# A change to a kernel

A Trainium2 kernel in raw Bass. Each change is traced through the code before it is run; then its result is given, and at the end why.

## The inputs

From the reference program:

~~~python
kernel_name = 'mk_decoder_postln_d4_seqx_r4_c4b520'
~~~

The reference program's inputs, by name, type and shape:

~~~text
x: float32 [8, 256, 256]
ctx_1024: float32 [8, 77, 256]
L0_attn_qkv_w: float32 [256, 768]
L0_attn_qkv_b: float32 [768]
L0_attn_w1_write: float32 [256, 64]
L0_attn_w2_write: float32 [256, 64]
L0_attn_w1_read: float32 [256, 64]
L0_attn_w2_read: float32 [256, 64]
L0_attn_kv_geo_w: float32 [256, 512]
L0_attn_out_w: float32 [256, 256]
L0_attn_out_b: float32 [256]
L0_attn_kv_gate: float32 []
L0_attn_mem_scale: float32 [16]
L0_attn_decay_logits: float32 [16]
L0_xattn_ln1_w: float32 [256]
L0_xattn_ln1_b: float32 [256]
L0_xattn_ln2_w: float32 [256]
L0_xattn_ln2_b: float32 [256]
L0_xattn_Wq: float32 [256, 1024]
L0_xattn_Wkv: float32 [256, 2048]
L0_xattn_Wo: float32 [1024, 256]
L0_ffn_router_w: float32 [256, 8]
L0_ffn_w1: float32 [8, 256, 256]
L0_ffn_w2: float32 [8, 256, 256]
L0_ffn_shared_gate_up: float32 [256, 512]
L0_ffn_shared_down: float32 [256, 256]
L0_ffn_shared_gate_w: float32 [256, 1]
L1_attn_Wq: float32 [256, 256]
L1_attn_bq: float32 [256]
L1_attn_Wk: float32 [256, 256]
L1_attn_bk: float32 [256]
L1_attn_Wv: float32 [256, 256]
L1_attn_bv: float32 [256]
L1_xattn_ln1_g: float32 [256]
L1_xattn_ln1_b: float32 [256]
L1_xattn_ln2_g: float32 [256]
L1_xattn_ln2_b: float32 [256]
L1_xattn_Wq: float32 [256, 1024]
L1_xattn_Wkv: float32 [256, 2048]
L1_xattn_Wo: float32 [1024, 256]
L1_ffn_expert_sel: float32 [16, 256]
L1_ffn_keys: float32 [16, 256, 64]
L1_ffn_values: float32 [16, 64, 256]
L1_ffn_route_scale: float32 [1]
L2_attn_Wq_w: float32 [256, 256]
L2_attn_Wq_b: float32 [256]
L2_attn_Wk_w: float32 [256, 256]
L2_attn_Wk_b: float32 [256]
L2_attn_Wv_w: float32 [256, 256]
L2_attn_Wv_b: float32 [256]
L2_attn_Wo_w: float32 [256, 256]
L2_attn_Wo_b: float32 [256]
L2_xattn_Wq: float32 [256, 256]
L2_xattn_bq: float32 [256]
L2_xattn_Wk: float32 [256, 256]
L2_xattn_bk: float32 [256]
L2_xattn_Wv: float32 [256, 256]
L2_xattn_bv: float32 [256]
L2_xattn_Wp: float32 [256, 256]
L2_xattn_bp: float32 [256]
L2_ffn_rhs: float32 [256, 256]
L3_attn_W_in: float32 [1024, 256]
L3_attn_b_in: float32 [1024]
L3_attn_W_gate: float32 [512, 256]
L3_attn_b_gate: float32 [512]
L3_attn_W_out: float32 [256, 512]
L3_attn_b_out: float32 [256]
L3_attn_A_log: float32 [512, 16]
L3_attn_B_mat: float32 [512, 16]
L3_attn_C_mat: float32 [512, 16]
L3_attn_D_vec: float32 [512]
L3_xattn_Wq: float32 [256, 256]
L3_xattn_bq: float32 [256]
L3_xattn_Wk: float32 [256, 256]
L3_xattn_bk: float32 [256]
L3_xattn_Wv: float32 [256, 256]
L3_xattn_bv: float32 [256]
L3_xattn_Wo: float32 [256, 256]
L3_xattn_bo: float32 [256]
L3_ffn_gate_w: float32 [256, 8]
L3_ffn_w1: float32 [8, 256, 1024]
L3_ffn_w2: float32 [8, 1024, 256]
~~~

## The kernel

This version passes the check below. Parts that the changes do not touch are left out, as marked.

~~~python
from collections import namedtuple
from contextlib import ExitStack
import numpy as np
import concourse.bass as bass
from concourse import mybir
F32 = mybir.dt.float32
BF16 = mybir.dt.bfloat16
I32 = mybir.dt.int32
U32 = mybir.dt.uint32
ALU = mybir.AluOpType
ACT = mybir.ActivationFunctionType
AX = mybir.AxisListType
P = 128
B = 8
T = 256
D = 256
C = D // P
TT = T // P
# ... lines 19 to 24 left out
EPS = 1e-5
MASKED = -1e30
BANK = 512
W_COLS = 9984
DH16 = D // H
HB = 64
# ... lines 31 to 35 left out
INT8_MAX = 127.0
ROUND = 1.5 * 2.0 ** 23
# ... lines 38 to 47 left out
    at, out = 0, {}
# ... lines 49 to 52 left out
CONST = columns([("ident", 128), ("causal", 128), ("causal_t", 128), ("block", 128), ("tri", 128), ("ones", 128),
                 ("steps", 256), ("past", 256), ("iota", 16), ("neg_half", 16), ("half", 64), ("row", 1),
                 ("head", HT), ("line_head", H), ("even", 1), ("odd", 1), ("sel", 3 * H)])
# ... lines 56 to 62 left out
PACK = [
    columns([("wq", C * D), ("bq", C), ("nat", C * 1024), ("nat_b", 512), ("write1", C * 192), ("write2", C * 192),
             ("read", C * 384), ("wo", C * D), ("bo", D), ("mem_scale", H), ("decay", H), ("kv_gate", 1), ("decay_rows", 3)]),
    columns(_XATT),
    columns([("w1", 8 * C * 256), ("w2", 8 * C * 256), ("gate_up", C * 512), ("down", C * 256), ("router", C * LOGITS)]),
    columns(_MHA),
# ... lines 69 to 77 left out
def part(image, table, name, chunks=None):
    at, n = table[name]
    v = image[:, at:at + n]
    return v.rearrange("p (c n) -> p c n", c=chunks) if chunks else v
def tail_dve(nc, S, dve, meanwhile=None):
    for tt in range(TT):
        nc.vector.bn_stats(S.bst[:, tt, :], S.ysb[:, tt, :])
    dve.drain()
    for tt in range(TT):
        last = nc.vector.bn_aggr(S.mv[:, tt, :], S.bst[:, tt, :])
# ... lines 88 to 94 left out
    for tt in range(TT):
        last = nc.vector.tensor_scalar(S.yn[:, tt, :], S.ysb[:, tt, :], S.mv[:, tt, 0:1], S.rstd[:, tt:tt + 1],
                                       ALU.subtract, ALU.mult)
# ... lines 98 to 104 left out
    nc.gpsimd.tensor_tensor(S.rstd[:], S.rstd[:], part(S.const, CONST, "neg_half")[:, 0:TT], ALU.pow)\
        .then_inc(S.ln_rstd, 1)
def tail_pool(nc, S, pool, b):
    pool_rstd(nc, S, pool)
    pool.wait_ge(S.yn_ready_pool, 1)
    pool.sem_inc(S.yn_ready_pool, -1)
    nc.gpsimd.tensor_copy(S.x_nat[:, bass.ds(b * TT, TT), :], S.yn[:]).then_inc(S.yn_free, 1)
def tail_pe(nc, S, pe, slot):
    pe.wait_ge(S.yn_ready_pe, 1)
    pe.sem_inc(S.yn_ready_pe, -1)
    for c in range(C):
        for tt in range(TT):
            last = nc.tensor.transpose(S.O[:, slot, (c * TT + tt) * P:(c * TT + tt + 1) * P],
                                       S.yn[:, tt, c * P:(c + 1) * P], S.ident)
    last.then_inc(S.yt_full, 1)
def tail_act(nc, S, act, slot, b):
    act.wait_ge(S.yt_full, 1)
    act.sem_inc(S.yt_full, -1)
    act.sem_inc(S.yn_free, 1)
    nc.scalar.activation(S.x_t[:, :, bass.ds(b * T, T)],
                         S.O[:, slot, :].rearrange("p (c t) -> p c t", c=C), ACT.Copy).then_inc(S.o_free[slot], 1)
def pool_residual(nc, S, pool, b, bias=None):
# ... lines 127 to 132 left out
        for tt in range(TT):
            last = nc.gpsimd.tensor_tensor(S.xres[:, tt, :], S.x_nat[:, bass.ds(b * TT + tt, 1), :].rearrange("p a d -> p (a d)"), bias, ALU.add)
        last.then_inc(S.xres_ready, 1)
def dve_output(nc, S, dve, slot, meanwhile=None):
# ... lines 137 to 161 left out
def settle(engine, mark, total):
    engine.wait_ge(mark, total)
    engine.sem_inc(mark, -total)
def cross16(nc, S, k, scale):
    W, TB, M = S.arena[k % 2], PACK[k], S.marks
# ... lines 167 to 169 left out
        def sb(name, shape, dt=F32):
            return ctx.enter_context(nc.sbuf_tensor(f"{name}_{k}", shape, dt))
        v2 = W[:, used:used + B * H * 32].rearrange("p (b h m) -> p b h m", b=B, h=H)
        k_pad = W[:, used + B * H * 32:used + B * H * 32 + 4 * NK].rearrange("p (c n) -> p c n", c=4)
        prob_t = sb("prob_t", [P, C, 4, 2, T])
# ... lines 175 to 181 left out
        ysb = sb("ysb_own", [P, 2, TT, D])
        bst = sb("bst_own", [P, 2, TT, 6])
        mv = sb("mv_own", [P, 2, TT, 2])
        rstd = sb("rstd_own", [P, 2, TT])
        ones2 = sb("ones2", [P, 2, 32])
# ... lines 187 to 294 left out
            def output(b):
                pe.wait_ge(M.attn_ready, b + 1)
                if 1 <= b < B - 1:
                    pe.wait_ge(M.xt_done, b)
                y = S_y if b < B - 1 else S_q
                for tt in range(TT):
                    for t in range(C):
                        last = nc.tensor.matmul(y[:, tt * D:(tt + 1) * D], attn_t[:, b % 2, t, tt * P:(tt + 1) * P], wo[:, t, :],
                                                start=(t == 0), stop=(t == C - 1))
                last.then_inc(M.y_full, 1)
            def transposed(b):
                pe.wait_ge(M.yn_ready, b + 1)
                y = S_y if b < B - 1 else S_q
                for c in range(C):
                    for tt in range(TT):
                        last = nc.tensor.transpose(y[:, (c * TT + tt) * P:(c * TT + tt + 1) * P],
                                                   S.x_nat[:, b * TT + tt, c * P:(c + 1) * P], S.ident)
                last.then_inc(M.yt_full, 1)
# ... lines 313 to 376 left out
            def transposed(b):
                act.wait_ge(M.yt_full, b + 1)
                y = S_y if b < B - 1 else S_q
                nc.scalar.activation(S.x_t[:, :, b * T:(b + 1) * T], y.rearrange("p (c t) -> p c t", c=C), ACT.Copy)\
                    .then_inc(M.xt_done, 1)
# ... lines 382 to 431 left out
            def normalised(b):
                dve.wait_ge(M.rstd_ready, b + 1)
                for tt in range(TT):
                    last = nc.vector.tensor_scalar(S.x_nat[:, b * TT + tt, :], ysb[:, b % 2, tt, :], mv[:, b % 2, tt, 0:1],
                                                   rstd[:, b % 2, tt:tt + 1], ALU.subtract, ALU.mult)
                last.then_inc(M.yn_ready, 1)
# ... lines 438 to 474 left out
            def residual(b):
                for tt in range(TT):
                    last = nc.gpsimd.tensor_tensor(xres[:, b % 2, tt, :], S.x_nat[:, b * TT + tt, :], bo, ALU.add)
                last.then_inc(M.xres_ready, 1)
# ... lines 479 to 486 left out
                nc.gpsimd.tensor_tensor(rstd[:, b % 2, :], rstd[:, b % 2, :], part(S.const, CONST, "neg_half")[:, 0:TT], ALU.pow)\
# ... lines 488 to 491 left out
def causal16(nc, S, k, scale):
    W, TB, M = S.arena[k % 2], PACK[k], S.marks
    used = sum(n for _, n in TB.values())
    with ExitStack() as ctx:
        def sb(name, shape, dt=F32):
            return ctx.enter_context(nc.sbuf_tensor(f"{name}_{k}", shape, dt))
        q_pad = W[:, used:used + 3 * 4 * T].rearrange("p (b c n) -> p b c n", b=3, c=4)
        k_pad = W[:, used + 12 * T:used + 24 * T].rearrange("p (b c n) -> p b c n", b=3, c=4)
        prob_t = sb("prob_t", [P, 3, 4 * BANK])
# ... lines 501 to 507 left out
        ysb = sb("ysb_own", [P, 2, TT, D])
        bst = sb("bst_own", [P, 2, TT, 6])
        mv = sb("mv_own", [P, 2, TT, 2])
        rstd = sb("rstd_own", [P, 2, TT])
        ones2 = sb("ones2", [P, 2, 32])
# ... lines 513 to 543 left out
        def _(pe):
# ... lines 545 to 570 left out
            def scores(b, f):
# ... lines 572 to 589 left out
                for j in range(4):
                    last = nc.tensor.matmul(bank(j).rearrange("p (m n) -> p m n", m=m)[:, :, n - P:n], S.ident_b,
                                            causal.unsqueeze(1).to_broadcast([P, m, P]), start=False, stop=True,
                                            skip_group_check=True)
# ... lines 594 to 603 left out
            def scores_t(b, f):
# ... lines 605 to 612 left out
                for i, c in enumerate(range(4) if f == 2 else (2 * f, 2 * f + 1)):
                    for j in range(4):
                        nc.tensor.matmul(bank(j)[:, i * n:(i + 1) * n], k_pad[32 * j:32 * j + 17, b % 3, c, kt * P:(kt + 1) * P],
                                         q_pad[32 * j:32 * j + 17, b % 3, c, kt * P:T], start=(i == 0), stop=False,
                                         skip_group_check=True)
                m = BANK // n
                for j in range(4):
                    last = nc.tensor.matmul(bank(j).rearrange("p (m n) -> p m n", m=m)[:, :, 0:P], S.ident_b,
                                            causal_t.unsqueeze(1).to_broadcast([P, m, P]), start=False, stop=True,
                                            skip_group_check=True)
                last.then_inc(M.st_full, 1)
            def product(b, t, kt):
# ... lines 625 to 643 left out
            def output(b):
# ... lines 645 to 655 left out
            def transposed(b):
                pe.wait_ge(M.yn_ready, b + 1)
                if b + 4 < B:
                    pe.wait_ge(M.v_sb, b + 5)
                y = S_y if b < B - 1 else S_q
                for c in range(C):
                    for tt in range(TT):
                        last = nc.tensor.transpose(y[:, (c * TT + tt) * P:(c * TT + tt + 1) * P],
                                                   S.x_nat[:, b * TT + tt, c * P:(c + 1) * P], S.ident)
                last.then_inc(M.yt_full, 1)
# ... lines 666 to 758 left out
            def transposed(b):
                act.wait_ge(M.yt_full, b + 1)
                y = S_y if b < B - 1 else S_q
                nc.scalar.activation(S.x_t[:, :, b * T:(b + 1) * T], y.rearrange("p (c t) -> p c t", c=C), ACT.Copy)\
                    .then_inc(M.xt_done, 1)
# ... lines 764 to 789 left out
        def _(dve):
# ... lines 791 to 813 left out
            def residual(b):
# ... lines 815 to 826 left out
            def normalised(b):
                dve.wait_ge(M.rstd_ready, b + 1)
                for tt in range(TT):
                    last = nc.vector.tensor_scalar(S.x_nat[:, b * TT + tt, :], ysb[:, b % 2, tt, :], mv[:, b % 2, tt, 0:1],
                                                   rstd[:, b % 2, tt:tt + 1], ALU.subtract, ALU.mult)
                last.then_inc(M.yn_ready, 1)
# ... lines 833 to 861 left out
        def _(pool):
            bo = part(W, TB, "bo")
            def residual(b):
                for tt in range(TT):
                    last = nc.gpsimd.tensor_tensor(xres[:, b % 2, tt, :], S.x_nat[:, b * TT + tt, :], bo, ALU.add)
                last.then_inc(M.xres_ready, 1)
# ... lines 868 to 876 left out
                nc.gpsimd.tensor_tensor(rstd[:, b % 2, :], rstd[:, b % 2, :], part(S.const, CONST, "neg_half")[:, 0:TT], ALU.pow)\
# ... lines 878 to 881 left out
def block16(nc, S, k, scale):
    W, TB, M = S.arena[k % 2], PACK[k], S.marks
    used = sum(n for _, n in TB.values())
    with ExitStack() as ctx:
        def sb(name, shape, dt=F32):
            return ctx.enter_context(nc.sbuf_tensor(f"{name}_{k}", shape, dt))
        q_pad = W[:, used:used + 3 * 4 * T].rearrange("p (b c n) -> p b c n", b=3, c=4)
        k_pad = W[:, used + 12 * T:used + 24 * T].rearrange("p (b c n) -> p b c n", b=3, c=4)
        prob_t = sb("prob_t", [P, 4, TT, 4, HB])
# ... lines 891 to 896 left out
        ones2 = sb("ones2", [P, 2, 32])
# ... lines 898 to 924 left out
        def _(pe):
            wq, wk, wv = (part(W, TB, name, C) for name in ("wq", "wk", "wv"))
            def queries(b):
                pe.wait_ge(M.k_sb, b + 1)
# ... lines 929 to 932 left out
                last.then_inc(M.q_full, 1)
            def keys(b):
                if b >= 1:
                    pe.wait_ge(M.q_sb, b)
# ... lines 937 to 940 left out
                last.then_inc(M.k_full, 1)
# ... lines 942 to 965 left out
            def scores_t(b):
# ... lines 967 to 971 left out
                for qt in range(TT):
                    for c in range(4):
                        for blk in range(2):
                            at = slice(qt * P + blk * HB, qt * P + (blk + 1) * HB)
                            for j in range(4):
                                last = nc.tensor.matmul(bank(j)[blk * HB:(blk + 1) * HB, (qt * 4 + c) * HB:(qt * 4 + c + 1) * HB],
# ... lines 978 to 980 left out
            def maxima_transposed(b):
                pe.wait_ge(M.max_done, b + 1)
                if b >= 4:
                    pe.wait_ge(M.xt_done, b - 3)
                elif b == 3:
                    pe.wait_ge(M.y_read, 1)
                else:
                    pe.wait_ge(M.v_sb, b + 1)
                for qt in range(TT):
                    last = nc.tensor.transpose(S_y[0:H, qt * P:(qt + 1) * P], neg_max[:, qt, :], S.ident)
                last.then_inc(M.neg_full, 1)
            def product(b):
                pe.wait_ge(M.exp_done, b + 1)
                pe.wait_ge(M.v_sb, b + 1)
                if b >= 1:
                    pe.wait_ge(M.attn_ready, b)
                for t in range(C):
                    for qt in range(TT):
                        at = (t * TT + qt) * HB
                        for s in range(2):
                            for blk in range(2):
                                keys_of = slice(blk * HB, (blk + 1) * HB)
                                for j in range(4):
                                    nc.tensor.matmul(S.O[32 * j:32 * j + 32, blk, at:at + HB],
# ... lines 1005 to 1020 stand in the diff
                if b + 3 < B:
                    pe.wait_ge(M.v_sb, b + 4)
                else:
                    pe.wait_ge(M.neg_sb, B)
                    pe.wait_ge(M.xt_done, b - 1)
                for tt in range(TT):
                    for t in range(C):
                        last = nc.tensor.transpose(S_y[:, (tt * C + t) * P:(tt * C + t + 1) * P],
                                                   attn_t[:, b % 2, t, tt * P:(tt + 1) * P], S.ident)
                last.then_inc(M.y_full, 1)
            def transposed(b):
                pe.wait_ge(M.yn_ready, b + 1)
                if b + 1 < B:
                    pe.wait_ge(M.y_read, b + 2)
                else:
                    pe.wait_ge(M.xt_done, b)
                for c in range(C):
                    for tt in range(TT):
                        last = nc.tensor.transpose(S_y[:, (c * TT + tt) * P:(c * TT + tt + 1) * P],
                                                   S.x_nat[:, b * TT + tt, c * P:(c + 1) * P], S.ident)
                last.then_inc(M.yt_full, 1)
# ... lines 1042 to 1083 left out
        def _(act):
            bk_even, bk_odd = part(W, TB, "bk_even"), part(W, TB, "bk_odd")
            even, odd = part(S.const, CONST, "even"), part(S.const, CONST, "odd")
            def keys(b):
                act.wait_ge(M.k_full, b + 1)
# ... lines 1089 to 1095 left out
                last.then_inc(M.k_sb, 1)
            def queries(b):
                act.wait_ge(M.q_full, b + 1)
# ... lines 1099 to 1101 left out
                last.then_inc(M.q_sb, 1)
# ... lines 1103 to 1106 left out
            def maxima(b):
                act.wait_ge(M.neg_full, b + 1)
                nc.scalar.activation(neg_t[:], S_y[0:H, 0:T], ACT.Copy).then_inc(M.neg_sb, 1)
            def transposed(b):
                act.wait_ge(M.yt_full, b + 1)
                nc.scalar.activation(S.x_t[:, :, b * T:(b + 1) * T], S_y.rearrange("p (c t) -> p c t", c=C), ACT.Copy)\
                    .then_inc(M.xt_done, 1)
# ... lines 1114 to 1134 left out
        def _(dve):
# ... lines 1136 to 1161 left out
            def residual(b):
# ... lines 1163 to 1173 left out
            def normalised(b):
                dve.wait_ge(M.rstd_ready, b + 1)
                for tt in range(TT):
                    last = nc.vector.tensor_scalar(S.x_nat[:, b * TT + tt, :], S.ysb[:, tt, :], S.mv[:, tt, 0:1],
                                                   S.rstd[:, tt:tt + 1], ALU.subtract, ALU.mult)
                last.then_inc(M.yn_ready, 1)
# ... lines 1180 to 1210 left out
                nc.gpsimd.tensor_tensor(S.rstd[:], S.rstd[:], part(S.const, CONST, "neg_half")[:, 0:TT], ALU.pow)\
# ... lines 1212 to 1215 left out
def geometry16(nc, S, k, scale):
    W, TB, M = S.arena[k % 2], PACK[k], S.marks
# ... lines 1218 to 1222 left out
        at = [(i, name) for i in range(-AHEAD, B + 4) for name, of in jobs.items() if 0 <= i + of < B]
# ... lines 1224 to 1227 left out
    with ExitStack() as ctx:
        def sb(name, shape, dt=F32):
            return ctx.enter_context(nc.sbuf_tensor(f"{name}_{k}", shape, dt))
# ... lines 1231 to 1249 left out
        prob_t = sb("prob_t", [P, 3, 4 * BANK])
# ... lines 1251 to 1259 left out
        ysb = sb("ysb_own", [P, 2, TT, D])
        bst = sb("bst_own", [P, 2, TT, 6])
        mv = sb("mv_own", [P, 2, TT, 2])
        rstd = sb("rstd_own", [P, 2, TT])
        ones2 = sb("ones2", [P, 2, 32])
# ... lines 1265 to 1297 left out
        def _(pe):
# ... lines 1299 to 1387 left out
            def scores(b, f):
# ... lines 1389 to 1406 left out
                for j in range(4):
                    last = nc.tensor.matmul(bank(j).rearrange("p (m n) -> p m n", m=m)[:, :, n - P:n], S.ident_b,
                                            causal.unsqueeze(1).to_broadcast([P, m, P]), start=False, stop=True,
                                            skip_group_check=True)
# ... lines 1411 to 1417 left out
            def scores_t(b, f):
# ... lines 1419 to 1426 left out
                for i, c in enumerate(range(4) if f == 2 else (2 * f, 2 * f + 1)):
                    for j in range(4):
                        nc.tensor.matmul(bank(j)[:, i * n:(i + 1) * n], k_pad[32 * j:32 * j + 17, b % 3, c, kt * P:(kt + 1) * P],
                                         q_pad[32 * j:32 * j + 17, b % 3, c, kt * P:T], start=(i == 0), stop=False,
                                         skip_group_check=True)
                m = BANK // n
                for j in range(4):
                    last = nc.tensor.matmul(bank(j).rearrange("p (m n) -> p m n", m=m)[:, :, 0:P], S.ident_b,
                                            causal_t.unsqueeze(1).to_broadcast([P, m, P]), start=False, stop=True,
                                            skip_group_check=True)
# ... lines 1437 to 1469 left out
            def transposed(b):
                pe.wait_ge(M.yn_ready, b + 1)
                if b < B - 1:
                    mixed_free(b + 4, "tail")
                y = S_y if b < B - 1 else S_q
                for c in range(C):
                    for tt in range(TT):
                        last = nc.tensor.transpose(y[:, (c * TT + tt) * P:(c * TT + tt + 1) * P],
                                                   S.x_nat[:, b * TT + tt, c * P:(c + 1) * P], S.ident)
                last.then_inc(M.ya_full, 1)
# ... lines 1480 to 1601 left out
            def transposed(b):
                mixed_full()
                y = S_y if b < B - 1 else S_q
                nc.scalar.activation(S.x_t[:, :, b * T:(b + 1) * T], y.rearrange("p (c t) -> p c t", c=C), ACT.Copy)\
                    .then_inc(M.yb_done, 1)
# ... lines 1607 to 1717 left out
            def normalised(b):
                dve.wait_ge(M.rstd_ready, b + 1)
                for tt in range(TT):
                    last = nc.vector.tensor_scalar(S.x_nat[:, b * TT + tt, :], ysb[:, b % 2, tt, :], mv[:, b % 2, tt, 0:1],
                                                   rstd[:, b % 2, tt:tt + 1], ALU.subtract, ALU.mult)
                last.then_inc(M.yn_ready, 1)
# ... lines 1724 to 1776 left out
            def residual(b):
                for tt in range(TT):
                    last = nc.gpsimd.tensor_tensor(xres[:, b % 2, tt, :], S.x_nat[:, b * TT + tt, :], bo, ALU.add)
                last.then_inc(M.xres_ready, 1)
# ... lines 1781 to 1801 left out
                    nc.gpsimd.tensor_tensor(rstd[:, b % 2, :], rstd[:, b % 2, :], part(S.const, CONST, "neg_half")[:, 0:TT], ALU.pow)\
# ... lines 1803 to 1811 left out
def perceiver(nc, S, k, contexts):
    W, TB, M = S.arena[k % 2], PACK[k], S.marks
# ... lines 1814 to 1831 left out
        at = PERCEIVER_JOBS.index(name)
        return job_at[b, at // 3, at % 3] + 1
    with ExitStack() as ctx:
        def sb(name, shape, dt=F32):
            return ctx.enter_context(nc.sbuf_tensor(f"{name}_{k}", shape, dt))
        q_t = [spare[:, 0:HP * T].rearrange("p (h t) -> p h t", h=HP), sb("q_t", [P, HP, T])[:]]
        at = HP * T
# ... lines 1839 to 1851 left out
        prob_t = sb("prob_t", [P, 2, 2, 3, T])
# ... lines 1853 to 2133 left out
            def normalised(b):
                dve.wait_ge(M.rstd_ready, b + 1)
                for tt in range(TT):
                    last = nc.vector.tensor_scalar(S.x_nat[:, b * TT + tt, :], S.ysb[:, tt, :], S.mv[:, tt, 0:1],
                                                   S.rstd[:, tt:tt + 1], ALU.subtract, ALU.mult)
                last.then_inc(M.yn_ready, 1)
# ... lines 2140 to 2197 left out
        def _(pool):
            neg_half = part(S.const, CONST, "neg_half")
# ... lines 2200 to 2209 left out
            def rstd(b):
# ... lines 2211 to 2246 left out
        last = nc.tensor.transpose(S.O[:, 0, i * P:(i + 1) * P], logits_t[:, i * P:(i + 1) * P], S.ident)
# ... lines 2248 to 2258 left out
    for tt in range(NT):
        nc.vector.max(top[:, tt, :], prob[:, tt, :])
    dve.drain()
    for tt in range(NT):
# ... lines 2263 to 2278 left out
def moe_silu(nc, S, k):
    W, TB = S.arena[k % 2], PACK[k]
    E, FC, NT = 8, 2, B * TT
    with ExitStack() as ctx:
        def sb(name, shape, dt=F32):
            return ctx.enter_context(nc.sbuf_tensor(f"{name}_{k}", shape, dt))
# ... lines 2285 to 2302 left out
        def _(pe):
# ... lines 2304 to 2337 left out
            def tail():
                pe.wait_ge(S.o_free[0], 1)
                pe.sem_inc(S.o_free[0], -1)
                tail_pe(nc, S, pe, 0)
# ... lines 2342 to 2448 left out
def moe_relu(nc, S, k):
    W, TB = S.arena[k % 2], PACK[k]
    E, EH, CHOSEN, NT = 16, 64, 4, B * TT
    HC = E * EH // P
    with ExitStack() as ctx:
        def sb(name, shape, dt=F32):
            return ctx.enter_context(nc.sbuf_tensor(f"{name}_{k}", shape, dt))
# ... lines 2456 to 2474 left out
        def _(pe):
# ... lines 2476 to 2489 left out
            def outputs():
                for tt in range(TT):
                    pe.wait_ge(S.h_ready, 1)
                    pe.sem_inc(S.h_ready, -1)
                    for j in range(2):
# ... lines 2495 to 2498 left out
                        last.then_inc(S.at_full, 1)
# ... lines 2500 to 2511 left out
                last.then_inc(S.y_full, 1)
            def tail():
                pe.wait_ge(S.o_free[1], 1)
                pe.sem_inc(S.o_free[1], -1)
                tail_pe(nc, S, pe, 1)
# ... lines 2517 to 2529 left out
        def _(act):
# ... lines 2531 to 2533 left out
            nc.scalar.activation(prob[:], prob[:], ACT.Exp, scale=-1.0).then_inc(S.p_ready, 1)
            def hidden_transposed():
                for tt in range(TT):
                    for j in range(2):
                        act.wait_ge(S.at_full, 1)
                        act.sem_inc(S.at_full, -1)
                        nc.scalar.activation(hid_t[:, 4 * j:4 * j + 4, tt * P:(tt + 1) * P],
                                             S.T[:, j, :].rearrange("p (c t) -> p c t", c=4), ACT.Copy).then_inc(S.t_free[j], 1)
# ... lines 2542 to 2545 left out
        def _(dve):
            dve.wait_ge(S.weights_ready[k], 16)
            each = [P, NT, E]
            dve.wait_ge(S.q_full, 1)
            dve.sem_inc(S.q_full, -1)
# ... lines 2551 to 2556 left out
            nc.vector.reciprocal(prob[:], prob[:])
            dve.drain()
            dve_top(nc, S, dve, gate, prob, top, index, index_f, pick, CHOSEN, E)
            nc.vector.tensor_reduce(total[:], gate[:], AX.X, ALU.add)
# ... lines 2561 to 2563 left out
            nc.vector.reciprocal(total[:], total[:])
# ... lines 2565 to 2569 left out
            with dve.Fori(0, B) as b:
                for tt in range(TT):
                    dve.wait_ge(S.h_full, 1)
                    dve.sem_inc(S.h_full, -1)
                    if tt == TT - 1:
                        dve.sem_inc(S.xc_free, 1)
                    nc.vector.scalar_tensor_tensor(hid[:, tt, :].rearrange("p (e h) -> p e h", e=E),
                                                   S.R[:, tt, :].rearrange("p (e h) -> p e h", e=E), 0.0,
                                                   gate[:, bass.ds(b * TT + tt, 1), :].rearrange("p a e -> p (a e)").unsqueeze(2).to_broadcast([P, E, EH]),
                                                   ALU.max, ALU.mult).then_inc(S.r_free[tt], 1)
                    dve.drain().then_inc(S.h_ready, 1)
                dve.wait_ge(S.y_full, 1)
                dve.sem_inc(S.y_full, -1)
                nc.vector.tensor_tensor(S.ysb[:], S.O[:, 0, :].rearrange("p (t d) -> p t d", t=TT), S.x_nat[:, bass.ds(b * TT, TT), :], ALU.add)\
                    .then_inc(S.o_free[0], 1)
                dve.drain()
                tail_dve(nc, S, dve)
        @block.gpsimd
        def _(pool):
# ... lines 2589 to 2595 stand in the diff
        rhs_i = sb("rhs_i", [P, C, D])
        rhs_q = sb("rhs_q", [P, C, D], BF16)
        col_scale = sb("col_scale", [P, 2])
# ... lines 2599 to 2713 stand in the diff
    used = sum(n for _, n in TB.values())
    CT, NS, DEEP, HELD, PAIR = 4, 16, 6, 10, 2
    UNITS = B // PAIR * CT
    STEPS = UNITS * NS
    with ExitStack() as ctx:
        def sb(name, shape, dt=F32):
            return ctx.enter_context(nc.sbuf_tensor(f"{name}_{k}", shape, dt))
        decay = W[:, used:used + DEEP * BANK].rearrange("p (s n) -> p s n", s=DEEP)
        top = W_COLS - HELD * BANK
        state = spare[:, top:W_COLS].rearrange("p (s n) -> p s n", s=HELD)
        delta = sb("delta", [P, 2, BANK])
        xp = sb("xp", [P, 2, BANK])
        u = sb("u", [P, 2, BANK])
        gated = sb("gated", [P, 3, BANK])
        odd = sb("odd", [P, BANK])
        neg_a = sb("neg_a", [P, CT, NS])
        bc = sb("bc", [P, CT, NS])
        half_bg = sb("half_bg", [P, CT, 1])
        diag = sb("diag", [P, CT, NS, HB])
        skip = sb("skip", [P, CT, P])
        swap = sb("swap", [P, P])
        halves = sb("halves", [P, HB])
        ysb = sb("ysb_own", [P, 2, TT, D])
# ... lines 2737 to 2744 left out
        def sums(i, a):
            return S.R[:, i % 2, a * BANK:(a + 1) * BANK]
# ... lines 2747 to 2751 left out
        def _(pe):
# ... lines 2753 to 2775 left out
            def summed(i, n):
# ... lines 2777 to 2780 left out
                for a in range(2):
                    for h in range(2):
                        rows, to = slice(h * HB, (h + 1) * HB), (h + a) % 2 * HB
# ... lines 2784 to 2786 left out
            def swapped(i):
                pe.wait_ge(M.odd_sb, i + 1)
                nc.tensor.matmul(sums(i, 0), swap[:], odd[:], start=False, stop=True, skip_group_check=True).then_inc(M.pv_full, 1)
            def output(i):
                g, ct = i // CT, i % CT
                if ct == 0:
                    if g >= 1:
                        pe.wait_ge(M.xt_done, PAIR * g)
# ... lines 2795 to 2799 left out
                for s in range(PAIR):
# ... lines 2801 to 2804 left out
                    if ct == CT - 1:
                        last.then_inc(M.y_full, 1)
            def transposed(b):
                pe.wait_ge(M.yn_ready, b + 1)
                for c in range(C):
                    for tt in range(TT):
                        last = nc.tensor.transpose(S.O[:, b % PAIR, (c * TT + tt) * P:(c * TT + tt + 1) * P],
                                                   S.x_nat[:, b * TT + tt, c * P:(c + 1) * P], S.ident)
                last.then_inc(M.yt_full, 1)
# ... lines 2814 to 2855 left out
        def _(act):
# ... lines 2857 to 2865 left out
            def decays(i, n):
# ... lines 2867 to 2869 left out
                nc.scalar.activation(decay[:, q % DEEP, :].rearrange("p (b t) -> p b t", b=PAIR)[:, :, 1:T],
                                     delta[:, i % 2, :].rearrange("p (b t) -> p b t", b=PAIR)[:, :, 1:T], ACT.Exp,
                                     scale=neg_a[:, i % CT, n:n + 1]).then_inc(M.exp_done, 1)
# ... lines 2873 to 2879 left out
            def transposed(b):
                act.wait_ge(M.yt_full, b + 1)
                nc.scalar.activation(S.x_t[:, :, b * T:(b + 1) * T], S.O[:, b % PAIR, :].rearrange("p (c t) -> p c t", c=C), ACT.Copy)\
                    .then_inc(M.xt_done, 1)
# ... lines 2884 to 2922 left out
        def _(dve):
# ... lines 2924 to 2934 left out
            def product(i):
                dve.wait_ge(M.pv_full, i + 1)
                dve.wait_ge(M.g_done, i + 1)
                nc.vector.scalar_tensor_tensor(gated[:, i % 3, :], gated[:, i % 3, :], 1.0, sums(i, 0), ALU.add, ALU.mult)\
                    .then_inc(M.prod_done, 1)
            def residual(b):
# ... lines 2941 to 2950 left out
            def normalised(b):
                dve.wait_ge(M.rstd_ready, b + 1)
                for tt in range(TT):
                    last = nc.vector.tensor_scalar(S.x_nat[:, b * TT + tt, :], ysb[:, b % 2, tt, :], S.mv[:, tt, 0:1],
                                                   S.rstd[:, tt:tt + 1], ALU.subtract, ALU.mult)
                last.then_inc(M.yn_ready, 1)
# ... lines 2957 to 3001 left out
                nc.gpsimd.tensor_tensor(S.rstd[:], S.rstd[:], part(S.const, CONST, "neg_half")[:, 0:TT], ALU.pow)\
                    .then_inc(M.rstd_ready, 1)
            settle(pool, M.ln_stat, B)
def moe_capacity(nc, S, k, out):
    W, TB = S.arena[k % 2], PACK[k]
# ... lines 3007 to 3013 left out
    with ExitStack() as ctx:
        def sb(name, shape, dt=F32):
            return ctx.enter_context(nc.sbuf_tensor(f"{name}_{k}", shape, dt))
# ... lines 3017 to 3034 left out
        bst = sb("bst", [P, NT, 6])
        mv = sb("mv", [P, NT, 2])
        rstd = sb("rstd", [P, NT])
# ... lines 3038 to 3047 left out
        def _(sp):
# ... lines 3049 to 3051 left out
            def rows(e, s):
                sp.wait_ge(S.xe_free[s], 1)
                sp.sem_inc(S.xe_free[s], -1)
                sp.dma_start(xe[:, s, 0:2, :], S.xe_dram[bass.ds(e * CAP, 2 * P), :].rearrange("(t p) d -> p t d", p=P)).then_inc(S.xe_ready[s], 16)
                sp.dma_start(xe[0:CAP - 2 * P, s, 2, :], S.xe_dram[bass.ds(e * CAP + 2 * P, CAP - 2 * P), :]).then_inc(S.xe_ready[s], 16)
# ... lines 3057 to 3314 left out
            nc.gpsimd.tensor_tensor(rstd[:], rstd[:], part(S.const, CONST, "neg_half"), ALU.pow).then_inc(S.ln_rstd, 1)
class Shared:
    pass
def decoder(nc, dram, layers=range(12)):
    with ExitStack() as ctx:
        S = Shared()
        def sb(name, shape, dt=F32):
            return ctx.enter_context(nc.sbuf_tensor(name, shape, dt))
# ... lines 3323 to 3326 left out
        S.max_ready = sem("max_ready")
        S.p_ready = sem("p_ready")
        S.o_full = sem("o_full")
        S.q_full = sem("q_full")
        S.logits_full = sem("logits_full")
        S.logits_sb = sem("logits_sb")
        S.v_full = sem("v_full")
        S.v_full_act = sem("v_full_act")
        S.h_full = sem("h_full")
        S.h_full_up = sem("h_full_up")
        S.y_full = sem("y_full")
        S.at_full = sem("at_full")
        S.yt_full = sem("yt_full")
        S.ln_stat = sem("ln_stat")
        S.ln_rstd = sem("ln_rstd")
        S.yn_ready_pe = sem("yn_ready_pe")
        S.yn_ready_pool = sem("yn_ready_pool")
        S.yn_free = sem("yn_free")
        S.x_ready = sem("x_ready")
        S.xres_ready = sem("xres_ready")
        S.xres_free = sem("xres_free")
        S.xc_ready = sem("xc_ready")
        S.xc_free = sem("xc_free")
        S.setup_act = sem("setup_act")
        S.setup_dve = sem("setup_dve")
        S.hid_free = sem("hid_free")
        S.h_ready = sem("h_ready")
        S.sg_ready = sem("sg_ready")
        S.sh_ready = sem("sh_ready")
        S.zeros_ready = sem("zeros_ready")
        S.slots_clear = sem("slots_clear")
        S.to_ready = sem("to_ready")
        S.scattered = sem("scattered")
        S.dispatched = sem("dispatched")
        S.combined = sem("combined")
        S.gathered = sems("gathered", 4)
        S.ye_free = sem("ye_free")
        S.ye_ready = sem("ye_ready")
        S.out_stored = sem("out_stored")
        S.r_free = sems("r_free")
# ... lines 3367 to 3537 left out
~~~

## The check

Each version is built for the chip and then run in the instruction-level simulator with its race detector on. The run must end, and the outputs must be finite and agree with the reference within bounds. A version can fail by a data race, a semaphore race, a deadlock, NaN or inf, wrong values, a read of memory that it has not written, or a refusal by the build. The simulator fills memory that was never written with NaN and refuses most reads of bytes that still belong to an earlier tile.

## Change 1, to the kernel above

~~~diff
--- before.py
+++ after.py
@@ -1005,16 +1005,13 @@
                                                      v2[keys_of, b % 3, qt, 8 * t + 2 * j + s, :],
                                                      prob_t[keys_of, j, qt, 2 * t + s, :], start=(s == 0), stop=(s == 1),
                                                      skip_group_check=True)
-                for t in range(C):
-                    for qt in range(TT):
-                        at = T + (t * TT + qt) * HB
-                        for s in range(2):
-                            for blk in range(2):
-                                keys_of = slice(blk * HB, (blk + 1) * HB)
-                                for j in range(4):
-                                    last = nc.tensor.matmul(S.O[32 * j:32 * j + 32, blk, at:at + HB], ones2[keys_of, s, :],
-                                                            prob_t[keys_of, j, qt, 2 * t + s, :], start=(s == 0), stop=(s == 1),
-                                                            skip_group_check=True)
+                for s in range(2):
+                    for blk in range(2):
+                        keys_of = slice(blk * HB, (blk + 1) * HB)
+                        for j in range(4):
+                            last = nc.tensor.matmul(S.O[32 * j:32 * j + 32, blk, T:2 * T], ones2[keys_of, s, :],
+                                                    prob_t[keys_of, j, :, s:4:2, :].rearrange("p q t n -> p t q n"),
+                                                    start=(s == 0), stop=(s == 1), skip_group_check=True)
                 last.then_inc(M.pv_full, 1)
             def output(b):
                 pe.wait_ge(M.attn_ready, b + 1)
@@ -2589,7 +2586,7 @@
             with pool.Fori(0, B) as b:
                 tail_pool(nc, S, pool, b)
 def int8_product(nc, S, k):
-    W, TB = S.arena[k % 2], PACK[k]
+    W, TB, M = S.arena[k % 2], PACK[k], S.marks
     with ExitStack() as ctx:
         def sb(name, shape, dt=F32):
             return ctx.enter_context(nc.sbuf_tensor(f"{name}_{k}", shape, dt))
@@ -2599,115 +2596,187 @@
         col_inv = sb("col_inv", [P, 2])
         col_wide = sb("col_wide", [P, 2, P])
         rhs_scale = sb("rhs_scale", [P, D])
-        row_scale = sb("row_scale", [P, TT])
+        row_scale = sb("row_scale", [P, 2, TT])
         row_inv = sb("row_inv", [P, TT])
-        lhs_i = sb("lhs_i", [P, TT, D])
-        lhs_q = sb("lhs_q", [P, C, T], BF16)
+        rows_i = sb("rows_i", [P, 2, TT, D])
+        rows_q = sb("rows_q", [P, 2, C, T], BF16)
+        ysb = sb("ysb_own", [P, 3, TT, D])
+        bst = sb("bst_own", [P, 2, TT, 6])
+        mv = sb("mv_own", [P, 2, TT, 2])
+        rstd = sb("rstd_own", [P, 2, TT])
         block = ctx.enter_context(nc.Block())
         @block.sync
         def _(sp):
             prefetch(nc, S, sp, k + 1)
         @block.tensor
         def _(pe):
-            pe.wait_ge(S.setup_dve, 1)
-            pe.sem_inc(S.setup_dve, -1)
-            pe.wait_ge(S.o_free[0], 1)
-            pe.sem_inc(S.o_free[0], -1)
+            def rows(b):
+                pe.wait_ge(M.q_sb, b + 1)
+                if b >= 2:
+                    pe.wait_ge(M.rows_ready, b - 1)
+                for c in range(C):
+                    for tt in range(TT):
+                        last = nc.tensor.transpose(S.T[:, b % 2, (c * TT + tt) * P:(c * TT + tt + 1) * P],
+                                                   rows_i[:, b % 2, tt, c * P:(c + 1) * P], S.ident)
+                last.then_inc(M.t_full, 1)
+            def product(b):
+                pe.wait_ge(M.rows_ready, b + 1)
+                if b >= 2:
+                    pe.wait_ge(M.y_read, b - 1)
+                for tt in range(TT):
+                    for c in range(C):
+                        last = nc.tensor.matmul(S.O[:, b % 2, tt * D:(tt + 1) * D], rows_q[:, b % 2, c, tt * P:(tt + 1) * P], rhs_q[:, c, :],
+                                                start=(c == 0), stop=(c == C - 1))
+                last.then_inc(M.y_full, 1)
+            def transposed(b):
+                pe.wait_ge(M.yn_ready, b + 1)
+                if b >= 2:
+                    pe.wait_ge(M.xt_done, b - 1)
+                for c in range(C):
+                    for tt in range(TT):
+                        last = nc.tensor.transpose(S.R[:, b % 2, (c * TT + tt) * P:(c * TT + tt + 1) * P],
+                                                   S.x_nat[:, b * TT + tt, c * P:(c + 1) * P], S.ident)
+                last.then_inc(M.yt_full, 1)
+            settle(pe, M.setup, 1)
             for kc in range(C):
                 for nb in range(C):
                     last = nc.tensor.transpose(S.O[:, 0, kc * D + nb * P:kc * D + (nb + 1) * P], rhs_i[:, nb, kc * P:(kc + 1) * P], S.ident)
-            last.then_inc(S.at_full, 1)
-            pe.wait_ge(S.o_free[1], 1)
-            pe.sem_inc(S.o_free[1], -1)
+            last.then_inc(M.k_full, 1)
             for nb in range(C):
                 last = nc.tensor.transpose(S.O[:, 1, nb * P:(nb + 1) * P], col_wide[:, nb, :], S.ident)
-            last.then_inc(S.at_full, 1)
-            def product():
-                pe.wait_ge(S.q_full, 1)
-                pe.sem_inc(S.q_full, -1)
-                pe.wait_ge(S.o_free[0], 1)
-                pe.sem_inc(S.o_free[0], -1)
-                for c in range(C):
-                    for tt in range(TT):
-                        last = nc.tensor.transpose(S.O[:, 0, (c * TT + tt) * P:(c * TT + tt + 1) * P], lhs_i[:, tt, c * P:(c + 1) * P], S.ident)
-                last.then_inc(S.at_full, 1)
-                pe.wait_ge(S.o_free[0], 1)
-                pe.sem_inc(S.o_free[0], -1)
-                for tt in range(TT):
-                    for c in range(C):
-                        last = nc.tensor.matmul(S.O[:, 0, tt * D:(tt + 1) * D], lhs_q[:, c, tt * P:(tt + 1) * P], rhs_q[:, c, :],
-                                                start=(c == 0), stop=(c == C - 1))
-                last.then_inc(S.y_full, 1)
-            def tail():
-                pe.wait_ge(S.o_free[1], 1)
-                pe.sem_inc(S.o_free[1], -1)
-                tail_pe(nc, S, pe, 1)
-            product()
-            with pe.Fori(0, B - 1):
-                product()
-                tail()
-            tail()
+            last.then_inc(M.k_full, 1)
+            rows(0)
+            settle(pe, M.k_sb, 2)
+            for i in range(1, B + 3):
+                if i - 1 < B:
+                    product(i - 1)
+                if i < B:
+                    rows(i)
+                if 0 <= i - 3 < B:
+                    transposed(i - 3)
+            settle(pe, M.q_sb, B)
+            settle(pe, M.rows_ready, B)
+            settle(pe, M.yn_ready, B)
+            settle(pe, M.xt_done, B)
         @block.scalar
         def _(act):
-            act.wait_ge(S.at_full, 1)
-            act.sem_inc(S.at_full, -1)
-            nc.scalar.activation(rhs_q[:].rearrange("p c n -> p (c n)"), S.O[:, 0, :], ACT.Copy).then_inc(S.o_free[0], 1)
-            act.wait_ge(S.at_full, 1)
-            act.sem_inc(S.at_full, -1)
-            nc.scalar.activation(rhs_scale[:], S.O[:, 1, 0:D], ACT.Copy).then_inc(S.o_free[1], 1)
-            act.drain().then_inc(S.setup_act, 1)
-            def rows():
-                act.wait_ge(S.at_full, 1)
-                act.sem_inc(S.at_full, -1)
-                nc.scalar.activation(lhs_q[:].rearrange("p c t -> p (c t)"), S.O[:, 0, :], ACT.Copy).then_inc(S.o_free[0], 1)
-            rows()
-            with act.Fori(0, B - 1) as b:
-                rows()
-                tail_act(nc, S, act, 1, b)
-            tail_act(nc, S, act, 1, B - 1)
+            def rows(b):
+                act.wait_ge(M.t_full, b + 1)
+                if b >= 2:
+                    act.wait_ge(M.y_full, b - 1)
+                nc.scalar.activation(rows_q[:, b % 2, :, :].rearrange("p c t -> p (c t)"), S.T[:, b % 2, :], ACT.Copy).then_inc(M.rows_ready, 1)
+            def transposed(b):
+                act.wait_ge(M.yt_full, b + 1)
+                nc.scalar.activation(S.x_t[:, :, b * T:(b + 1) * T], S.R[:, b % 2, 0:BANK].rearrange("p (c t) -> p c t", c=C), ACT.Copy)\
+                    .then_inc(M.xt_done, 1)
+            act.wait_ge(M.k_full, 1)
+            nc.scalar.activation(rhs_q[:].rearrange("p c n -> p (c n)"), S.O[:, 0, :], ACT.Copy).then_inc(M.k_sb, 1)
+            settle(act, M.k_full, 2)
+            nc.scalar.activation(rhs_scale[:], S.O[:, 1, 0:D], ACT.Copy).then_inc(M.k_sb, 1)
+            for i in range(B + 3):
+                if i < B:
+                    rows(i)
+                if 0 <= i - 3 < B:
+                    transposed(i - 3)
+            settle(act, M.t_full, B)
+            settle(act, M.yt_full, B)
         @block.vector
         def _(dve):
-            def quantise(out, x, scale, inv):
-                nc.vector.tensor_reduce(scale[:], x, AX.X, ALU.max, apply_absolute_value=True)
-                dve.drain()
-                nc.vector.tensor_scalar(scale[:], scale[:], 1e-12, 1.0 / INT8_MAX, ALU.max, ALU.mult)
-                dve.drain()
-                nc.vector.reciprocal(inv[:], scale[:])
-                dve.drain()
+            def absmax(x, scale):
+                nc.vector.tensor_reduce(scale, x, AX.X, ALU.max, apply_absolute_value=True)
+            def scaled(scale):
+                nc.vector.tensor_scalar(scale, scale, 1e-12, 1.0 / INT8_MAX, ALU.max, ALU.mult)
+            def rounded(out, x, inv):
                 for t in range(2):
                     nc.vector.tensor_scalar(out[:, t, :], x[:, t, :], inv[:, t:t + 1], ROUND, ALU.mult, ALU.add)
-                dve.drain()
-                nc.vector.tensor_scalar(out[:], out[:], ROUND, INT8_MAX, ALU.subtract, ALU.min)
-                dve.drain()
-                return nc.vector.tensor_scalar(out[:], out[:], -INT8_MAX, None, ALU.max)
-            def rows(b):
-                quantise(lhs_i, S.x_nat[:, bass.ds(b * TT, TT), :], row_scale, row_inv).then_inc(S.q_full, 1)
-            def output(b, meanwhile=None):
-                dve.wait_ge(S.y_full, 1)
-                dve.sem_inc(S.y_full, -1)
-                for tt in range(TT):
-                    last = nc.vector.scalar_tensor_tensor(S.ysb[:, tt, :], S.O[:, 0, tt * D:(tt + 1) * D], row_scale[:, tt:tt + 1],
+            def bounded(out):
+                return nc.vector.tensor_scalar(out, out, ROUND, INT8_MAX, ALU.subtract, ALU.min)
+            def result(b):
+                dve.wait_ge(M.y_full, b + 1)
+                if b >= 3:
+                    dve.wait_ge(M.yn_ready, b - 2)
+                for tt in range(TT):
+                    last = nc.vector.scalar_tensor_tensor(ysb[:, b % 3, tt, :], S.O[:, b % 2, tt * D:(tt + 1) * D], row_scale[:, b % 2, tt:tt + 1],
                                                           rhs_scale[:], ALU.mult, ALU.mult)
-                last.then_inc(S.o_free[0], 1)
-                dve.drain()
-                nc.vector.tensor_tensor(S.ysb[:], S.ysb[:], S.x_nat[:, bass.ds(b * TT, TT), :], ALU.add)
-                dve.drain()
-                tail_dve(nc, S, dve, meanwhile)
+                last.then_inc(M.y_read, 1)
+            def statistics(b):
+                dve.wait_ge(M.xres_ready, b + 1)
+                for tt in range(TT):
+                    nc.vector.bn_stats(bst[:, b % 2, tt, :], ysb[:, b % 3, tt, :])
+            def aggregates(b):
+                for tt in range(TT):
+                    last = nc.vector.bn_aggr(mv[:, b % 2, tt, :], bst[:, b % 2, tt, :])
+                last.then_inc(M.ln_stat, 1)
             dve.wait_ge(S.weights_ready[k], 16)
-            quantise(rhs_i, part(W, TB, "rhs_t", C), col_scale, col_inv)
+            rhs = part(W, TB, "rhs_t", C)
+            absmax(rhs, col_scale[:])
+            dve.drain()
+            scaled(col_scale[:])
+            dve.drain()
+            nc.vector.reciprocal(col_inv[:], col_scale[:])
+            absmax(S.x_nat[:, 0:TT, :], row_scale[:, 0, :])
+            dve.drain()
+            rounded(rhs_i, rhs, col_inv)
+            dve.drain()
+            bounded(rhs_i[:])
             for nb in range(C):
                 nc.vector.tensor_copy(col_wide[:, nb, :], col_scale[:, nb:nb + 1].to_broadcast([P, P]))
-            dve.drain().then_inc(S.setup_dve, 1)
-            dve.wait_ge(S.setup_act, 1)
-            dve.sem_inc(S.setup_act, -1)
-            rows(0)
-            with dve.Fori(0, B - 1) as b:
-                output(b, lambda: rows(b + 1))
-            output(B - 1)
+            dve.drain()
+            nc.vector.tensor_scalar(rhs_i[:], rhs_i[:], -INT8_MAX, None, ALU.max)
+            dve.drain().then_inc(M.setup, 1)
+            for i in range(B + 2):
+                x = S.x_nat[:, min(i, B - 1) * TT:min(i + 1, B) * TT, :]
+                if 0 < i < B:
+                    absmax(x, row_scale[:, i % 2, :])
+                if 0 <= i - 1 < B:
+                    result(i - 1)
+                dve.drain()
+                if i < B:
+                    scaled(row_scale[:, i % 2, :])
+                if 0 <= i - 2 < B:
+                    statistics(i - 2)
+                dve.drain()
+                if i < B:
+                    nc.vector.reciprocal(row_inv[:], row_scale[:, i % 2, :])
+                if 0 <= i - 2 < B:
+                    aggregates(i - 2)
+                dve.drain()
+                if i < B:
+                    if i >= 2:
+                        dve.wait_ge(M.t_full, i - 1)
+                    rounded(rows_i[:, i % 2, :, :], x, row_inv)
+                    dve.drain()
+                    bounded(rows_i[:, i % 2, :, :]).then_inc(M.q_full, 1)
+            settle(dve, M.y_full, B)
+            settle(dve, M.xres_ready, B)
         @block.gpsimd
         def _(pool):
-            with pool.Fori(0, B) as b:
-                tail_pool(nc, S, pool, b)
+            def bounded(b):
+                pool.wait_ge(M.q_full, b + 1)
+                nc.gpsimd.tensor_scalar(rows_i[:, b % 2, :, :], rows_i[:, b % 2, :, :], -INT8_MAX, None, ALU.max).then_inc(M.q_sb, 1)
+            def residual(b):
+                pool.wait_ge(M.y_read, b + 1)
+                nc.gpsimd.tensor_tensor(ysb[:, b % 3, :, :], ysb[:, b % 3, :, :], S.x_nat[:, b * TT:(b + 1) * TT, :], ALU.add).then_inc(M.xres_ready, 1)
+            def normalised(b):
+                pool.wait_ge(M.ln_stat, b + 1)
+                nc.gpsimd.tensor_scalar(rstd[:, b % 2, :], mv[:, b % 2, :, 1], EPS, None, ALU.add)
+                pool.drain()
+                nc.gpsimd.tensor_tensor(rstd[:, b % 2, :], rstd[:, b % 2, :], part(S.const, CONST, "neg_half")[:, 0:TT], ALU.pow)
+                pool.drain()
+                for tt in range(TT):
+                    last = nc.gpsimd.tensor_scalar(S.x_nat[:, b * TT + tt, :], ysb[:, b % 3, tt, :], mv[:, b % 2, tt, 0:1],
+                                                   rstd[:, b % 2, tt:tt + 1], ALU.subtract, ALU.mult)
+                last.then_inc(M.yn_ready, 1)
+            for i in range(B + 2):
+                if 0 <= i - 1 < B:
+                    residual(i - 1)
+                if i < B:
+                    bounded(i)
+                if 0 <= i - 2 < B:
+                    normalised(i - 2)
+            settle(pool, M.q_full, B)
+            settle(pool, M.y_read, B)
+            settle(pool, M.ln_stat, B)
 def selective_scan(nc, S, k):
     W, TB, M = S.arena[k % 2], PACK[k], S.marks
     spare = S.arena[(k + 1) % 2]
~~~

### Trace

1. Hunks in order.
 - `block16.product`: the ones matmuls (S.O columns T:2T, both banks) go from 64-column pieces to one 256-column matmul per (s, blk, j), with a 4-D view of `prob_t`.
 - `int8_product` header: `M = S.marks`.
 - Buffers: `row_scale`, `rows_i`, `rows_q` get 2 slots; new `ysb` (3 slots), `bst`, `mv`, `rstd` (2 slots).
 - PE: batch loop unrolled; transposes into S.T, products into S.O, output transposes into S.R.
 - ACT: copies T to `rows_q`, R to `x_t`.
 - DVE: interleaved quantise, result, statistics.
 - Pool: lower clamp, residual, rstd and normalise.

2. Ones matmul addressing. The old column was `T + (t*TT+qt)*HB`: 256, 320, 384, 448. The new output T:2T is 256 columns; `prob_t[keys_of, j, :, s:4:2, :]` gives [q=2, t=2, n=64], rearranged to t q n, so column (t*2+q)*64+n holds index 2t+s of the fourth axis of `prob_t`. The same elements meet. Steps are 128, 256, 1 elements over three free dimensions, 256 moving columns, under 512. Output is flat while rhs has three free dimensions, with equal counts. Whether the builder compares ranks is not shown.

3. Accumulation bits. Do the starts destroy anything? For bank blk and quadrant j, s=0 starts once over all 256 columns, then s=1 adds with no start between. Value columns 0:256 were finished earlier; a start clears bits, not data. Keys 0:64 go to bank 0 and 64:128 to bank 1, so the row tiles still use separate banks. `last` is the final matmul, and the Trainium skill's TensorE page has matmuls complete in program order.

4. Setup in `int8_product`. DVE: absmax, drain, scaled, drain, reciprocal, drain, `rounded`, drain, `bounded`, drain, lower clamp, drain with `M.setup`. Each same-engine read-after-write has a drain. `row_scale[:, 0, :]` for batch 0 is written here, and the loop skips absmax at i=0. PE then fills O[0], O[1], raising `k_full` to 2; ACT drains them and raises `k_sb` to 2.

5. The removed `setup_act` wait guarded DVE's read of `rhs_scale`. Is it now open? `result(0)` waits `y_full` 1, from `product(0)`, which follows `settle(pe, M.k_sb, 2)`, which follows ACT's copy of `rhs_scale`. That chain closes it, and also protects `rhs_q` and the reuse of O[0], O[1].

6. `rows_i` slots. At i=2 DVE waits `t_full` 1, so PE `rows(0)` has read slot 0; that followed `q_sb` 1, hence Pool's clamp. At i=5 the wait is 4, at i=7 it is 6: always `rows(i-2)`. DVE raises `q_full` on the second op, after a drain; Pool waits i+1 before its in-place clamp.

7. T and `rows_q`. PE `rows(2)` waits `rows_ready` 1 before T[0]; `rows(7)` waits 6. ACT `rows(2)` waits `y_full` 1 before overwriting `rows_q` slot 0, read by `product(0)`; at 7 it waits 6. T is [P,2,512] by its use in `moe_relu`, so each slot is a bank.

8. O and R. `product(2)` waits `y_read` 1 before O[0]; `product(7)` waits 6. R has 1024 columns per slot (`e=16, h=64`), so `0:BANK` is one bank; `transposed(2)` waits `xt_done` 1, `transposed(7)` waits 6. No bank is open to two engines.

9. `row_scale`. At i=3 absmax writes slot 1, whose last reader, `result(1)`, ran at i=2 before several drains. `result(2)` at i=3 reads slot 0. `row_inv` is read by `rounded`, then rewritten after two further drains.

10. `ysb` with 3 slots. `result(3)` writes slot 0 after `yn_ready` 1, meaning `normalised(0)` is done; `result(7)` writes slot 1 after `yn_ready` 5, meaning `normalised(4)`. Residual waits `y_read`, statistics waits `xres_ready`, normalise waits `ln_stat`. In order.

11. `mv` has only 2 slots and no wait of its own. Can `aggregates(2)` overwrite mv[0] under `normalised(0)`? It runs at i=4 after `result(3)`, which waited `yn_ready` 1. `aggregates(6)`, at i=8, follows `result(7)`, which waited 5: `normalised(4)` done. For `aggregates(7)` at i=9 there is no result; `statistics(7)` waits `xres_ready` 8, raised by `residual(7)` in Pool's trip 8, behind `normalised(5)` of trip 7.

12. Does that Pool order hold at completion? The Pool queue is strict FIFO; a core starts an instruction only after its share of the one before, and completion joins all eight. So the end of `residual(7)` implies `normalised(5)` has finished. `bst` is DVE-only and drained.

13. `x_nat`. Pool overwrites batch b after `ln_stat` b+1, raised in DVE's trip b+2, after `rounded(b)` of trip b. PE reads after `yn_ready`. The clamped index for i≥8 yields no used view. Pool's rstd chain has both drains; its ops use only SBUF, as Pool requires. Whether the builder takes pointer scalars on Pool `tensor_scalar` is not contradicted by the Trainium skill.

14. Progress. PE: rows(0); then product(i-1), rows(i), transposed(i-3). DVE trip i needs `y_full` i, issued by PE before rows(i), which needs DVE trip i. `statistics(i-2)` needs residual(i-2) from Pool trip i-1, which waits for `y_read` i-1 from DVE trip i-1. transposed(i-3) needs normalised(i-3) of Pool trip i-1, fed by DVE trip i-1. ACT's rows(i) comes before its transposed(i-3), as on PE. Tails at i=8, 9, 10 follow the same order; no cycle.

15. Settles. Setup 1, `k_full` 2, `k_sb` 2, and eight each for `q_full`, `q_sb`, `t_full`, `rows_ready`, `y_full`, `y_read`, `xres_ready`, `ln_stat`, `yn_ready`, `yt_full`, `xt_done`: each subtracted once. Foreign waiters: DVE on `t_full` 6, ACT on `y_full` 6, PE on `y_read` 6, DVE on `yn_ready` 5. Each precedes, through later data, the final event that its settler has waited for. The old `o_free` takes and gives were balanced, so removing both leaves their value.

16. Space: about 9.4 KB is added to an otherwise small block, while `causal16` has a 24 KB `prob_t`. Small. The declaration of `S.marks` is left out, so `setup`, `t_full` and `rows_ready` cannot be confirmed there.

17. Weighing: no fault found. The riskiest access is `aggregates(7)` into `mv` slot 1, closed by `dve.wait_ge(M.xres_ready, b + 1)` through Pool order. What remains is builder acceptance of the 4-D operand and the unseen marks. The forecast is a pass.

Verdict before the run: it passes the check (chance of passing: 84 in 100).

### Result

The version passed the check. It also gave the right result on a Trainium2 chip.

## Why change 1 passed

A near version deadlocked:

~~~text
DeadlockException: Deadlock detected!
simulate(): machine quiescent with 29 timeline(s) still parked — deadlock:
  core 0 I-21219: parked on SemWait { wait: SyncWait { sync_type: semaphore, id: 178, ant_name: Some("a_q_sb"), wait_mode: sem_ge_imm, wait_value: Some(2), wait_reg: None }, receive_overhead_ns: 29 }
  core 0 I-21369: parked on SemWait { wait: SyncWait { sync_type: semaphore, id: 206, ant_name: Some("a_t_full"), wait_mode: sem_ge_imm, wait_value: Some(2), wait_reg: None }, receive_overhead_ns: 8 }
[cut]
~~~

From that version to this one:

~~~diff
--- before.py
+++ after.py
@@ -2649,8 +2649,8 @@
             settle(pe, M.k_sb, 2)
             for i in range(1, B + 3):
+                if i - 1 < B:
+                    product(i - 1)
                 if i < B:
                     rows(i)
-                if i - 1 < B:
-                    product(i - 1)
                 if 0 <= i - 3 < B:
                     transposed(i - 3)
~~~

The easiest place to break is the order of the two calls in PE's loop. At i=1 the passing version issues `product(i - 1)` before `rows(i)`.

`rows(1)` waits `pe.wait_ge(M.q_sb, b + 1)`, value 2. Pool raises that in `bounded(1)`, but in its trip 1 `residual(0)` comes first and waits `M.y_read` 1. DVE raises `y_read` in `result(0)`, which waits `M.y_full` 1, and only PE's `product(0)` raises that. DVE also runs `result(0)` before `rounded` of batch 1, so `q_full` 2 depends on `product(0)` too. With `product(0)` first, it needs only `rows_ready` 1, and every later link follows.

The near version puts `rows(1)` first, so PE parks on `q_sb` 2 with `product(0)` queued behind it: a closed cycle. The message shows `a_q_sb` parked at `wait_value: Some(2)` and `a_t_full` at 2. The latter is likely ACT's `rows(1)`, `act.wait_ge(M.t_full, b + 1)`, starved by the same PE call. The other parked waits are cut.

The deciding rule comes from the code: each engine's waits are met in program order, and a wait must not stand in front of the instruction on which its own increment depends. The message shows PE's wait in the cycle; the waits of DVE and Pool are not in the printed part and are traced from the code.

The trace in hindsight. The forecast was right. Step 14 decided it: it follows "product(i-1), rows(i), transposed(i-3)" and shows that DVE trip i needs `y_full` i before `rows(i)` can be fed. It does not say what the reverse order would do, and the closing step ranks the `mv` access as riskiest instead.

No step's conclusion is false. Step 9 undercounts the drains between `rounded` and the next `reciprocal`: there are three, one after `rounded` and two in the next trip, so `row_inv` is still safe. The recount agrees: 9368 bytes added, `yn_ready` 5 before `result(7)`, and `xres_ready` 8 before `aggregates(7)`.

The result settles the doubts in steps 2, 13 and 16: the 4-D operand and Pool's pointer scalars are accepted, and the unseen marks exist. Those steps rested on unprinted lines or builder behaviour.

To carry over. When a hand-pipelined loop runs stages of different batches on several engines, trace the first trip for each order of calls: a stage that waits on another engine must not precede, on its own queue, the stage that this engine needs first.
